# A change to a kernel

A Trainium2 kernel in Tile. Each change is traced through the code before it is run; then its result is given, and at the end why.

## The inputs

From the reference program:

~~~python
kernel_name = 'mk_conv_seq_d4_conv_nchw192_388dd7'
~~~

The reference program's inputs, by name, type and shape:

~~~text
x: float32 [4, 192, 64, 64]
L0_conv_ln_g: float32 [192]
L0_conv_ln_b: float32 [192]
L0_conv_m1_in_w: float32 [768, 192]
L0_conv_m1_conv_w: float32 [384, 4]
L0_conv_m1_conv_b: float32 [384]
L0_conv_m1_x_w: float32 [44, 384]
L0_conv_m1_dt_w: float32 [384, 12]
L0_conv_m1_dt_b: float32 [384]
L0_conv_m1_A_log: float32 [384, 16]
L0_conv_m1_D: float32 [384]
L0_conv_m1_out_w: float32 [192, 384]
L0_conv_m2_in_w: float32 [768, 192]
L0_conv_m2_conv_w: float32 [384, 4]
L0_conv_m2_conv_b: float32 [384]
L0_conv_m2_x_w: float32 [44, 384]
L0_conv_m2_dt_w: float32 [384, 12]
L0_conv_m2_dt_b: float32 [384]
L0_conv_m2_A_log: float32 [384, 16]
L0_conv_m2_D: float32 [384]
L0_conv_m2_out_w: float32 [192, 384]
L1_conv_ln1_g: float32 [192]
L1_conv_ln1_b: float32 [192]
L1_conv_in_proj_w: float32 [768, 192]
L1_conv_conv1d_w: float32 [384, 1, 3]
L1_conv_conv1d_b: float32 [384]
L1_conv_x_proj_w: float32 [44, 384]
L1_conv_dt_proj_w: float32 [384, 12]
L1_conv_dt_proj_b: float32 [384]
L1_conv_A_log: float32 [384, 16]
L1_conv_Dskip: float32 [384]
L1_conv_out_proj_w: float32 [192, 384]
L1_conv_dw_w: float32 [192, 1, 3, 3]
L1_conv_bn_g: float32 [192]
L1_conv_bn_b: float32 [192]
L1_conv_bn_mean: float32 [192]
L1_conv_bn_var: float32 [192]
L1_conv_ln2_g: float32 [192]
L1_conv_ln2_b: float32 [192]
L1_conv_mlp_w1: float32 [768, 192]
L1_conv_mlp_b1: float32 [768]
L1_conv_mlp_w2: float32 [192, 768]
L1_conv_mlp_b2: float32 [192]
L2_conv_w1: float32 [48, 192]
L2_conv_gamma: float32 [48]
L2_conv_beta: float32 [48]
L2_conv_running_mean: float32 [48]
L2_conv_running_var: float32 [48]
L2_conv_w2: float32 [1728, 48]
L2_conv_b2: float32 [1728]
L2_conv_bias: float32 [192]
L3_conv_norm1_g: float32 [192]
L3_conv_norm1_b: float32 [192]
L3_conv_w_sed: float32 [16, 192, 192]
L3_conv_proj_w: float32 [192, 192]
L3_conv_proj_b: float32 [192]
L3_conv_norm2_g: float32 [192]
L3_conv_norm2_b: float32 [192]
L3_conv_fc1_w: float32 [192, 768]
L3_conv_fc1_b: float32 [768]
L3_conv_fc2_w: float32 [768, 192]
L3_conv_fc2_b: float32 [192]
~~~

## The kernel

This version passes the check below. Parts that the changes do not touch are left out, as marked.

~~~python
# ... lines 1 to 5 stand in the diff
import concourse.tile as tile
from concourse import mybir
from concourse._compat import with_exitstack
from concourse.bass_utils import run_bass_kernel_spmd
from concourse.masks import make_identity
F32 = mybir.dt.float32
AF = mybir.ActivationFunctionType
ALU = mybir.AluOpType
AX = mybir.AxisListType
PSUM = bass.MemoryType.PSUM
DRAM = bass.MemoryType.DRAM
NB = 4
C = 192
CP = 96
HW = 64
L = HW * HW
DI = 384
ND = DI // 128
NS = 16
RK = 12
HID = 768
NH = HID // 128
T = 512
NT = L // T
NQ = 12
EPS = 1e-5
WIN = 4
# ... lines 33 to 45 stand in the diff
    def add(self, name, a):
        shape = a.shape[1:]
        n = int(np.prod(shape))
        assert a.shape[0] == self.parts
        self.at[name] = (self.width, shape)
        self.arrays.append(a.reshape(self.parts, n))
        self.width += n
    def array(self):
        return np.ascontiguousarray(np.concatenate(self.arrays, axis=1))
    def views(self, t):
        out = {}
        for name, (at, shape) in self.at.items():
            v = t[:, at : at + int(np.prod(shape))]
            if len(shape) == 2:
                v = v.rearrange("p (a b) -> p a b", a=shape[0])
            elif len(shape) == 3:
                v = v.rearrange("p (a b c) -> p a b c", a=shape[0], b=shape[1])
            out[name] = v
        return out
def chunked(a, p):
    a = a.reshape((a.shape[0] // p, p) + a.shape[1:])
    return np.moveaxis(a, 0, 1)
# ... lines 68 to 74 stand in the diff
            return x
        h = len(x) // 2
        return np.concatenate([conj(x[:h]), -x[h:]])
    def mult(a, b):
        n = len(a)
        if n == 1:
            return a * b
        h = n // 2
        a1, a2, b1, b2 = a[:h], a[h:], b[:h], b[h:]
        return np.concatenate(
            [mult(a1, b1) - mult(conj(b2), a2), mult(b2, a1) + mult(a2, conj(b1))]
# ... lines 86 to 91 stand in the diff
        self.ready = [0] * n
        self.now = 0
    def add(self, lane, gen):
        self.lanes[lane].append(gen)
    def tick(self):
        self.now += 1
        for n, lane in enumerate(self.lanes):
            if lane and self.now >= self.ready[n]:
                try:
                    self.ready[n] = self.now + next(lane[0])
                except StopIteration:
                    lane.popleft()
    def until(self, done):
        while not done():
            self.tick()
    def drain(self):
        self.until(lambda: not any(self.lanes))
class Piece:
    def __init__(self, pe=0.0, wait=0, after=(), burst=False, bank=False, lock=False):
        self.pe, self.wait, self.after, self.burst = pe, wait, after, burst
        self.bank, self.lock = bank, lock
class Behind:
    BANKS = 2
    def __init__(self, psum, tile, act, dve, lanes=4):
        self.psum, self.tile, self.act, self.dve = psum, tile, act, dve
        self.lanes = [deque() for _ in range(lanes)]
        self.says = [None] * lanes
        self.ready = [0] * lanes
        self.now, self.held, self.budget, self.pending = 0, 0, 0.0, []
        self.locked = False
    def add(self, lane, gen, said=None):
        self.lanes[lane].append((gen, said or Piece(1.7, bank=True)))
    def bank(self, shape, name):
        self.held += 1
        return self.psum.tile(shape, F32, name=name, tag="mm")
    def later(self, fn, dve=False, bank=True):
        done = [False]
        self.pending.append((self.now + (self.dve if dve else self.act), fn, done, bank))
        return done
    def issue(self, everything=False):
        keep = []
        for entry in self.pending:
# ... lines 134 to 138 left out
            else:
                keep.append(entry)
        self.pending = keep
    def try_lane(self, n, edge, force=False, idle=True):
        lane = self.lanes[n]
        if not lane:
            return None
        if self.says[n] is None:
            self.says[n] = lane[0][1]
            self.ready[n] = self.now + self.says[n].wait
# ... lines 149 to 153 left out
        if not force and (self.now < self.ready[n] or (p.burst and not edge)):
            return None
        self.locked |= p.lock
        try:
            said = next(lane[0][0])
            self.says[n] = said
            self.ready[n] = self.now + said.wait
        except StopIteration:
            lane.popleft()
            self.says[n] = None
        return p
    def tick(self, edge):
        self.now += 1
        self.issue()
        self.budget = min(self.budget + self.tile, self.tile)
        n = 0
        while n < len(self.lanes):
            p = self.try_lane(n, edge, idle=self.budget > 0)
            if p is None:
                n += 1
                continue
            self.budget -= p.pe
            if p.burst:
                edge = False
            if p.pe:
                n = 0
    def force(self, until):
        while not until():
            self.now += 1
            self.issue(True)
            if not any(self.try_lane(n, True, True) for n in range(len(self.lanes))):
                assert until() or self.pending, "stuck"
    def drain(self):
        self.force(lambda: not any(self.lanes) and not self.pending)
class NormT:
    FIRST = dict(pe=1.7, bank=True)
    def __init__(self, nc, const, work, behind):
        self.nc, self.work, self.behind = nc, work, behind
        self.mean_w = const.tile([CP, CP], F32, name="mean_w")
        nc.vector.memset(self.mean_w, 1.0 / C)
# ... lines 194 to 199 left out
    def run(self, x, g, b, d, which):
# ... lines 201 to 205 left out
        h = behind.later(
            lambda: nc.vector.tensor_tensor(
                d, x, mean.unsqueeze(1).broadcast_to([CP, 2, T]), ALU.subtract
# ... lines 209 to 211 left out
        yield Piece(after=[h], wait=3, lock=True)
        sq = self.work.tile([CP, 2, T], F32, name="ln_sq", bufs=1)
        nc.scalar.activation(sq, d, AF.Square)
        yield Piece(2.5, wait=2, bank=True)
        var = behind.bank([128, nq], "var")
        for q in range(nq):
            for k in range(2):
                nc.tensor.matmul(
                    var[:, q : q + 1],
                    sq[:, k, bass.ts(q, 128)],
# ... lines 222 to 226 left out
        rs = self.work.tile([128, nq], F32, name="ln_rs", tag=f"ln_rs{which}", bufs=1)
# ... lines 228 to 231 left out
        yield Piece(1.3, after=[h], wait=4, bank=True)
# ... lines 233 to 241 left out
        h = behind.later(
            lambda: nc.vector.tensor_tensor(
                d, d, rb.unsqueeze(1).broadcast_to([CP, 2, T]), ALU.mult
# ... lines 245 to 247 left out
        yield Piece(after=[h], wait=3)
        for k in range(2):
            nc.scalar.activation(
                d[:, k, :], d[:, k, :], AF.Identity, scale=g[:, k : k + 1], bias=b[:, k : k + 1]
            )
class MlpT:
    def __init__(self, nc, work, w1, b1, w2, behind):
        self.nc, self.work, self.w1, self.b1, self.w2 = nc, work, w1, b1, w2
        self.behind = behind
    def run(self, x, taken, last):
        nc, behind = self.nc, self.behind
        made = []
        for m in range(NH):
# ... lines 261 to 269 left out
            made.append(
# ... lines 271 to 277 left out
        yield Piece(after=made, burst=True)
        nc.scalar.activation(h, h, AF.Gelu)
        for k in range(2):
# ... lines 281 to 292 left out
            h_last = behind.later(lambda k=k, ps=ps: last(k, ps), dve=True)
        yield Piece(after=[h_last])
# ... lines 295 to 300 left out
class Mamba:
    def __init__(
        self, nc, name, taps, ins, const, work, psum_y, psum_a, dram, ident, ex, behind, shared=()
    ):
        self.behind, self.y_free, self.shared = behind, True, shared
        self.nc, self.name, self.taps, self.ex = nc, name, taps, ex
        self.work, self.psum_y, self.psum_a = work, psum_y, psum_a
        self.dram = dram
# ... lines 309 to 333 left out
    def front(self, xn, first, u):
        nc, K, behind = self.nc, self.taps, self.behind
        raw = self.work.tile([128, ND, K - 1 + T], F32, name="raw", bufs=1)
        if first:
            nc.gpsimd.memset(self.halo, 0.0)
        nc.gpsimd.tensor_copy(raw[:, :, 0 : K - 1], self.halo)
        def project(e, to):
            ps = behind.bank([128, T], "ps_in")
            for k in range(2):
                nc.tensor.matmul(
                    ps, self.in_w[:, k, bass.ts(e, 128)], xn[:, k, :], start=(k == 0), stop=(k == 1)
                )
            return behind.later(lambda: nc.scalar.copy(to, ps))
        made = []
        for d in range(ND):
            yield Piece(1.7, bank=True)
            made.append(project(d, raw[:, d, K - 1 :]))
        halves = []
        for d in range(ND):
            for j in range(K):
                if j % 2 == 0:
                    yield Piece(1.7 if j < K - 1 else 0.85, bank=j == 0, after=made + u["free"][:1])
# ... lines 356 to 362 left out
            halves.append(
# ... lines 364 to 370 left out
        yield Piece(after=halves, burst=True)
        nc.scalar.activation(xc, xc, AF.Silu)
        yield Piece(2.6, bank=True, wait=2)
        ps = behind.bank([RK + 2 * NS, T], "ps_x")
# ... lines 375 to 393 left out
        yield Piece(after=halves, burst=True)
# ... lines 395 to 402 left out
        yield Piece(1.7, bank=True, after=u["free"][1:])
        u["rows"] = rows
        z = u["z"] = self.work.tile([128, ND, T], F32, name="z", bufs=2)
        made = []
# ... lines 407 to 411 left out
        yield Piece(after=made, burst=True)
        nc.scalar.activation(z, z, AF.Silu)
        u["silu"] = True
    def load(self, u, pair, i):
        t = u["rows", pair, i] = self.work.tile([128, 4, T], F32, name=("dtE", "dtxE")[i], bufs=2)
        for j in range(4):
            row = 128 * (pair // 2) + 32 * j + 16 * (pair % 2)
# ... lines 419 to 421 left out
    def spread(self, u, o):
        B = u["B", o] = self.psum_a.tile([128, T], F32, name=f"B{o}", bufs=1)
# ... lines 424 to 430 left out
            v = self.work.tile([128, T], F32, name=f"{n}{o}", bufs=2 if n == "C" else 1)
# ... lines 432 to 436 left out
    def product(self, u, k):
        apart = k in self.shared
        if apart:
            h = self.work.tile([128, 4, T], F32, name="h_apart", bufs=2)
        else:
            h = self.work.tile([128, 4, T], F32, name="h", bufs=3)
        engine, B = (self.nc.gpsimd, "Bs") if apart else (self.nc.vector, "B")
        engine.tensor_tensor(
            h, u["rows", k // 2, 1], u[B, k % 2].unsqueeze(1).broadcast_to([128, 4, T]), ALU.mult
        )
        u["h", k] = h
# ... lines 448 to 462 left out
    def read(self, u, k):
# ... lines 464 to 471 left out
    def sum(self, u, k):
        i, h = k % 4, u.pop(("h", k))
        if i == 0:
            u["ys"] = self.psum_y.tile([128, T], F32, name="y")
        for j in range(4):
            self.nc.tensor.matmul(
                u["ys"][32 * j : 32 * j + 32, :],
                self.ex.gather[:, i // 2, :],
                h[:, j, :],
                start=(i == 0),
                stop=(i == 3 and not self.shared),
                skip_group_check=bool(self.shared),
            )
        if i == 3 and self.shared:
            c = k // 4
            self.nc.tensor.matmul(
                u["ys"],
                self.skip_w[:, c, :],
                u["xc"][:, c, :],
                start=False,
                stop=True,
                skip_group_check=True,
            )
# ... lines 495 to 508 left out
class Scans:
    AHEAD = 2
# ... lines 511 to 517 left out
    def at(self, i, fn):
        self.due.setdefault(i, []).append(fn)
    def tile(self, i):
        n, r = divmod(i, 4 * NQ)
        return self.units[n][0], self.units[n][1], r // 4, r % 4
    def run(self):
        n = len(self.units) * 4 * NQ
        m, u, _, _ = self.tile(0)
# ... lines 526 to 544 left out
    def step(self, i, n):
        m, u, k, j = self.tile(i)
        _, _, first, before, after = self.units[i // (4 * NQ)]
# ... lines 548 to 551 left out
        to = i + (12 if k % 2 else 8)
        if j == 0 and to < n:
            m2, u2, k2, _ = self.tile(to)
# ... lines 555 to 560 left out
        if j == 1 and k >= NQ - 2 and i + 8 < n:
            m2, u2, _, _ = self.tile(i + 8)
            m2.spread(u2, k - (NQ - 2))
            self.behind.budget -= 0.85
        if j == 2 and i + 6 < n:
            m2, u2, k2, _ = self.tile(i + 6)
# ... lines 567 to 569 left out
        if j == 3:
            self.behind.force(lambda: ("C", k % 2) in u)
            m.read(u, k)
            if k >= NQ - 2 and i + 8 < n:
                m2, u2, _, _ = self.tile(i + 8)
                self.behind.add(0, m2.spread_C(u2, k - (NQ - 2)), Piece(0.85, bank=True))
            if i + 1 < n:
                m2, u2, k2, _ = self.tile(i + 1)
# ... lines 578 to 597 left out
    def sum(self, m, u, k):
        m.sum(u, k)
        self.behind.budget -= 1.06
def two_mambas(tc, x, gb_ap, m_ins, ex_aps, out):
    nc = tc.nc
    nq = T // 128
    with ExitStack() as ctx:
        const = ctx.enter_context(tc.tile_pool(name="l0_const", bufs=1))
        work = ctx.enter_context(tc.tile_pool(name="l0_work", bufs=2))
        dram = ctx.enter_context(tc.tile_pool(name="l0_dram", bufs=3, space=DRAM))
        psum = ctx.enter_context(tc.tile_pool(name="l0_mm", bufs=2, space=PSUM))
        psum_y = ctx.enter_context(tc.tile_pool(name="l0_y", bufs=1, space=PSUM))
        psum_a = ctx.enter_context(tc.tile_pool(name="l0_a", bufs=1, space=PSUM))
# ... lines 611 to 628 left out
        def norm(u):
# ... lines 630 to 642 left out
            nc.gpsimd.tensor_tensor(shift, mv[:, :, 0], rs, ALU.mult)
            nc.gpsimd.tensor_scalar(shift, shift, -1.0, None, ALU.mult)
            yield Piece(wait=3)
            xs = work.tile([128, nq, C], F32, name="xs", bufs=1)
            for q in range(nq):
                nc.scalar.activation(
                    xs[:, q, :], xt[:, q, :], AF.Identity, scale=rs[:, q : q + 1], bias=shift[:, q : q + 1]
# ... lines 650 to 653 left out
            for k in range(2):
# ... lines 655 to 660 left out
                h = behind.later(
                    lambda k=k, ps=ps: nc.scalar.activation(
                        xT[:, k, :], ps, AF.Identity, scale=gb[:, k, 0:1], bias=gb[:, k, 1:2]
# ... lines 664 to 666 left out
            u["normed"][0] = True
        def front(u, i):
            yield from mambas[i].front(u["xT"], u["t"] == 0, u[i])
        def back(u):
            o = work.tile([128, nq, C], F32, name="o", bufs=2)
            made = []
            for q in range(nq):
                yield Piece(2.6, bank=True, wait=0 if q else 2)
                ps = behind.bank([128, C], "ps_out")
# ... lines 676 to 694 left out
                made.append(behind.later(lambda q=q, ps=ps: nc.scalar.copy(o[:, q, :], ps)))
            mambas[0].y_free = mambas[1].y_free = True
            yield Piece(after=made)
            u["added"][0] = True
            rows = out[u["b"], bass.ts(u["t"], T), :]
            nc.sync.dma_start(rows.rearrange("(q p) c -> p q c", p=128), o)
        units = [{"b": bi, "t": t, 0: {}, 1: {}, "added": [False], "normed": [False]} for bi in range(NB) for t in range(NT)]
        stream = []
        for n, u in enumerate(units):
            following = units[n + 1] if n + 1 < len(units) else None
            def before(i, n=n, u=u, following=following):
                if i == 0 and following:
                    load(following)
                    last = [units[n - 1]["added"]] if n else []
                    behind.add(3, norm(following), Piece(wait=3, after=last))
                if following:
                    behind.add(1, front(following, i), Piece(after=[following["normed"]]))
            for i in range(2):
                stream.append(
                    (
# ... lines 715 to 718 left out
                        (lambda u=u: behind.add(2, back(u), Piece())) if i else (lambda: None),
                    )
                )
        with tc.manual_schedule():
            load(units[0])
            behind.add(3, norm(units[0]), Piece())
            for i in range(2):
                behind.add(1, front(units[0], i), Piece(after=[units[0]["normed"]]))
            Scans(nc, stream, behind).run()
            behind.drain()
def mamba_block(tc, x, p96, p96_ap, p128, p128_ap, m_in, ex_aps, out, sums):
    nc = tc.nc
    with ExitStack() as ctx:
        const = ctx.enter_context(tc.tile_pool(name="l1_const", bufs=1))
        work = ctx.enter_context(tc.tile_pool(name="l1_work", bufs=2))
        dram = ctx.enter_context(tc.tile_pool(name="l1_dram", bufs=3, space=DRAM))
        psum = ctx.enter_context(tc.tile_pool(name="l1_mm", bufs=2, space=PSUM))
        psum_y = ctx.enter_context(tc.tile_pool(name="l1_y", bufs=1, space=PSUM))
        psum_a = ctx.enter_context(tc.tile_pool(name="l1_a", bufs=1, space=PSUM))
# ... lines 738 to 746 left out
        mamba = Mamba(
            nc, "m", 3, m_in, const, work, psum_y, psum_a, dram, ln.ident, ex, behind
# ... lines 749 to 754 left out
        nc.vector.tensor_tensor(bn_s, bn_s, w["bn_g"], ALU.mult)
        nc.vector.tensor_tensor(bn_t, bn_s, w["bn_mean"], ALU.mult)
        nc.vector.tensor_tensor(bn_t, w["bn_b"], bn_t, ALU.subtract)
# ... lines 758 to 771 left out
        def norm(u):
            xn = u["xn"] = work.tile([CP, 2, T], F32, name="xn", bufs=1)
            yield from ln.run(u["x"], w["ln1_g"], w["ln1_b"], xn, 1)
        def front(u):
            yield from mamba.front(u["xn"], u["t"] == 0, u["m"])
        def back(u):
# ... lines 778 to 780 left out
            inside = slice(1, HW + 1)
# ... lines 782 to 788 left out
            made = []
            for k in range(2):
# ... lines 791 to 800 left out
                made.append(
# ... lines 802 to 812 left out
            yield Piece(after=made)
# ... lines 814 to 818 left out
        def tail(b, t):
            s = strips[b, t]
            x2 = work.tile([CP, 2, T], F32, name="x2", bufs=2)
            made = []
            for k in range(2):
# ... lines 824 to 836 left out
                made.append(
                    behind.later(
                        lambda k=k, ps=ps: nc.scalar.activation(
# ... lines 840 to 842 left out
                            scale=bn_s[:, k : k + 1],
# ... lines 844 to 847 left out
            yield Piece(after=made, burst=True)
            nc.scalar.activation(x2, x2, AF.Gelu)
# ... lines 850 to 856 left out
            xn = work.tile([CP, 2, T], F32, name="xn2", tag="xn2", bufs=1)
            yield from ln.run(x2, w["ln2_g"], w["ln2_b"], xn, 2)
            units[b * NT + t]["past"][0] = True
            taken[0] = [False]
            behind.add(3, end(b, t, x2, xn, taken[0]), Piece(1.7, bank=True, wait=2))
        def end(b, t, x2, xn, taken):
            def last(k, ps):
# ... lines 864 to 872 left out
            yield from mlp.run(xn, taken, last)
# ... lines 874 to 883 left out
        for n, u in enumerate(units):
# ... lines 885 to 890 left out
        def after(n):
            u = units[n]
            b, t = u["b"], u["t"]
            behind.add(0, back(u), Piece(after=[units[n - 3]["past"]] if n > 2 else ()))
            first = [u["done"]] + ([units[n - 3]["ended"]] if n > 2 else [])
            for t2 in ([t - 1] if t else []) + ([t] if t == NT - 1 else []):
                behind.add(2, tail(b, t2), Piece(2.6, bank=True, after=first, wait=2))
        stream = [
            (mamba, u["m"], u["t"] == 0, lambda n=n: before(n), lambda n=n: after(n))
            for n, u in enumerate(units)
        ]
        with tc.manual_schedule():
            for u in units[:3]:
                load(u)
            behind.add(1, norm(units[0]))
            behind.add(1, front(units[0]), Piece())
            behind.add(1, norm(units[1]))
            Scans(nc, stream, behind).run()
            behind.drain()
def conv_and_windows(tc, x, sums, packs, aps, out):
    nc = tc.nc
    half, ALL = (slice(0, 64), slice(64, 128)), slice(0, 128)
    W = slice(0, NWIN)
    with ExitStack() as ctx:
        ctx.enter_context(tc.manual_schedule())
        const = ctx.enter_context(tc.tile_pool(name="l2_const", bufs=1))
# ... lines 917 to 923 stand in the diff
            return packs[name].views(t)
        w = pack("b48", nc.scalar) | pack("b96", nc.scalar) | pack("bv", nc.sync)
        def load(b, i2):
            img = work.tile([128, 3, WIN * WIN, 2, HW + 2], F32, name="img", bufs=1)
            nc.gpsimd.memset(img[:, :, :, :, 0 : HW + 2 : HW + 1], 0.0)
            if i2 == 0:
                nc.gpsimd.memset(img[:, 0:2, 0, 0, 1 : HW + 1], 0.0)
            for c, parts, ch, a in PIECES:
                rows = x[b, ch, :].rearrange("p (r i c) -> p r i c", i=WIN, c=HW)
                for v in range(2):
                    i = 2 * i2 + a - 1 + v
                    dst = img[parts, c, :, v, 1 : HW + 1]
                    if i < 0:
                        nc.sync.dma_start(dst[:, 1:, :], rows[:, :-1, WIN - 1, :])
                    else:
                        nc.sync.dma_start(dst, rows[:, :, i, :])
            return img
        def weights():
            eps = const.tile([128, 1], F32, name="eps")
            nc.vector.memset(eps, EPS)
            bn_s = const.tile([C // 4, 1], F32, name="bn_s")
            bn_t = const.tile([C // 4, 1], F32, name="bn_t")
            nc.scalar.activation(bn_s, w["var"], AF.Sqrt, bias=eps[: C // 4, :])
            nc.vector.reciprocal(bn_s, bn_s)
            nc.vector.tensor_tensor(bn_s, bn_s, w["gamma"], ALU.mult)
            nc.vector.tensor_tensor(bn_t, bn_s, w["mean"], ALU.mult)
            nc.vector.tensor_tensor(bn_t, w["beta"], bn_t, ALU.subtract)
# ... lines 951 to 955 left out
            ps = bank("ps_se")[: C // 4, 0, :NB]
# ... lines 957 to 960 left out
            se = const.tile([C // 4, NB], F32, name="se")
            nc.scalar.activation(se, ps, AF.Relu, scale=bn_s, bias=bn_t)
            wt = const.tile([128, 3, 4, NB], F32, name="wt")
            w2 = work.tile([C // 4, 4, 3, 128], F32, name="w2", tag="hid", bufs=1)
            nc.scalar.dma_start(w2, aps["se_w2"])
            ps = bank("ps_wt")[:, 0, : 3 * 4 * NB].rearrange("p (c j b) -> p c j b", c=3, j=4)
            for c in range(3):
                for j in range(4):
                    nc.tensor.matmul(
                        ps[:, c, j, :], w2[:, j, c, :], se, start=True, stop=True
                    )
            nc.vector.tensor_tensor(
                wt, ps, w["b2"].unsqueeze(3).broadcast_to([128, 3, 4, NB]), ALU.add
            )
            return eps, wt
        def bank(name):
            return psum.tile([128, 2, T], F32, name=name, tag="mm")
# ... lines 978 to 1017 stand in the diff
            nc.scalar.activation(rs, var[:, :, W], AF.Sqrt, bias=eps)
            nc.vector.reciprocal(rs, rs)
# ... lines 1020 to 1037 stand in the diff
                        at = j + tap % 3
                        src = img[:, c, :, tap // 3, at : at + HW - 3 : WIN]
                        wk = wt[:, c, tap, b : b + 1]
                        if tap == 3:
# ... lines 1042 to 1143 stand in the diff
                    for s, p, cols in sides:
                        nc.tensor.matmul(
                            ps[p], w["fc2_w"][:, m, cols], h[:, m, s, :], start=(m == 0), stop=(m == NH - 1)
                        )
                nc.vector.scalar_tensor_tensor(
                    o[:, c, :, j::WIN],
                    ps.rearrange("p (r c) -> p r c", c=HW // WIN),
                    w["fc2_b"][:, c : c + 1],
                    x3[:, c, :].rearrange("p (r c) -> p r c", c=HW // WIN),
# ... lines 1153 to 1177 stand in the diff
    dram = ctx.enter_context(tc.tile_pool(name="images", bufs=1, space=DRAM))
    x1 = dram.tile([NB, L * C], F32, name="x1")
    x2 = dram.tile([NB, C, L], F32, name="x2")
    keep = ctx.enter_context(tc.tile_pool(name="keep", bufs=1))
    sums = keep.tile([CP, 2, NB * NT], F32, name="sums")
    def m_ins(name):
        return packs[name], aps[name], aps[f"{name}_in_w"], aps[f"{name}_dt_w"]
    two_mambas(
        tc,
        aps["x"],
        aps["ln_gb"],
        [m_ins("m1"), m_ins("m2")],
        (aps["spread"], aps["gather"]),
        x1.rearrange("b (t c) -> b t c", c=C),
    )
    mamba_block(
# ... lines 1194 to 1196 left out
        aps["a96"],
        packs["a128"],
        aps["a128"],
        m_ins("m"),
        (aps["spread"], aps["gather"]),
# ... lines 1202 to 1204 left out
    conv_and_windows(tc, x2, sums, packs, aps, out)
def scan_order(a):
    a = a.reshape(ND, 4, 2, 16, 2, 8)
    return a.transpose(3, 5, 0, 2, 4, 1).reshape(128, NQ, 4)
def scan_matrices():
    spread = np.zeros((RK + 2 * NS, 4, 16, 8), np.float32)
# ... lines 1211 to 1213 left out
    gather = np.zeros((16, 8, 2, 2, 16), np.float32)
# ... lines 1215 to 1217 left out
    return spread.reshape(RK + 2 * NS, 4, 128), gather.reshape(128, 2, 32)
def laid_out(inputs):
    arrays, packs = {}, {}
    def mamba(name, in_w, conv_w, conv_b, x_w, dt_w, dt_b, A_log, D, out_w):
# ... lines 1222 to 1230 left out
        ):
            p.add(n, a if n == "A_log" else chunked(a, 128))
        arrays[f"{name}_in_w"] = chunked(in_w.T, CP)
        arrays[f"{name}_dt_w"] = dt_w.T
# ... lines 1235 to 1240 left out
    arrays["x"] = inputs["x"].reshape(NB, L, C)
    ln = np.stack([inputs["L0_conv_ln_g"], inputs["L0_conv_ln_b"]], axis=1)
    arrays["ln_gb"] = chunked(ln, CP)
    i = {k[len("L1_conv_") :]: v for k, v in inputs.items() if k.startswith("L1_conv_")}
    mamba(
        "m",
        i["in_proj_w"],
        i["conv1d_w"].reshape(DI, -1),
# ... lines 1249 to 1257 left out
    for n in ("ln1_g", "ln1_b", "bn_g", "bn_b", "bn_mean", "bn_var", "ln2_g", "ln2_b"):
        p.add(n, chunked(i[n], CP))
    p.add("dw", chunked(i["dw_w"].reshape(C, 9), CP))
    p.add("w1", chunked(i["mlp_w1"].T, CP))
    p.add("b2", chunked(i["mlp_b2"], CP))
    p = packs["a128"] = Pack(128)
    p.add("b1", chunked(i["mlp_b1"], 128))
    p.add("w2", chunked(i["mlp_w2"].T, 128))
    i = {k[len("L2_conv_") :]: v for k, v in inputs.items() if k.startswith("L2_conv_")}
    i |= {k[len("L3_conv_") :]: v for k, v in inputs.items() if k.startswith("L3_conv_")}
    p = packs["b48"] = Pack(C // 4)
    for n, k in (
        ("gamma", "gamma"),
        ("beta", "beta"),
        ("mean", "running_mean"),
        ("var", "running_var"),
    ):
        p.add(n, i[k].reshape(C // 4, 1))
    arrays["se_w2"] = paired(i["w2"].reshape(C, 9, C // 4)[:, :4]).transpose(3, 2, 1, 0)
    p = packs["b96"] = Pack(CP)
    p.add("w1", chunked(i["w1"].T, CP))
    p = packs["bv"] = Pack(128)
    p.add("b2", paired(i["b2"].reshape(C, 9)[:, :4]))
    for n in ("bias", "norm1_g", "norm1_b", "proj_b", "norm2_g", "norm2_b", "fc2_b"):
# ... lines 1282 to 1297 stand in the diff
    return {n: np.ascontiguousarray(a) for n, a in arrays.items()}, packs
def kernel(**inputs):
    inputs = {k: np.asarray(v) for k, v in inputs.items()}
    arrays, packs = laid_out(inputs)
    nc = bacc.Bacc("TRN2", target_bir_lowering=False, num_devices=1)
    aps, feeds = {}, {}
    for n, a in arrays.items():
        feeds[f"in_{n}"] = a
        aps[n] = nc.dram_tensor(
            f"in_{n}", a.shape, mybir.dt.from_np(a.dtype), kind="ExternalInput"
        ).ap()
    out = nc.dram_tensor("out_0", (NB, C, HW, HW), F32, kind="ExternalOutput").ap()
    with tile.TileContext(nc) as tc:
        program(tc, aps, packs, out)
    r = run_bass_kernel_spmd(nc, [feeds], core_ids=[0])
    return r.results[0]["out_0"]
~~~

## The check

Each version is built for the chip and then run in the instruction-level simulator with its race detector on. The run must end, and the outputs must be finite and agree with the reference within bounds. A version can fail by a data race, a semaphore race, a deadlock, NaN or inf, wrong values, a read of memory that it has not written, or a refusal by the build. The simulator fills memory that was never written with NaN and refuses most reads of bytes that still belong to an earlier tile. Tile gives a tile its slot at its first write; tiles of one tag take their slots in the order in which the code first writes them, while other ready work may be reordered; a deadlock over slots is found when the kernel is built. The race detector takes semaphore waits and drains, with what follows from them, as order. Queue order serves between TensorE's matmuls and transposes, except in the row-tile case below; on another engine it does not order a compute instruction's write after an earlier compute instruction's read, whatever the distance. It also counts as data races, when nothing orders them, two engines on one PSUM bank and 32-partition quadrant, reads included; two matmuls from different row tiles of one tiling mode into one bank and quadrant; and two Pool instructions in which different Q7 cores both read or both write the same 16 partitions, the cores being counted from each operand's start partition. A wait on an engine's compute instruction covers its earlier compute instructions. Most reads of SBUF or PSUM bytes last written under another tensor's name are refused, padding included.

## Change 1, to the kernel above

~~~diff
--- before.py
+++ after.py
@@ -1,5 +1,6 @@
 from collections import deque
 from contextlib import ExitStack
+from itertools import zip_longest
 import numpy as np
 import concourse.bacc as bacc
 import concourse.bass as bass
@@ -33,13 +34,15 @@
 NPOS = WIN * WIN
 NWIN = L // NPOS
 NP = NPOS // 2
-AHEAD = 2
+XW, X3 = 3, 3
 PIECES = (
     (0, slice(0, 128), slice(0, 128), 0),
     (1, slice(0, 64), slice(128, 192), 0),
-    (1, slice(64, 128), slice(0, 64), 1),
-    (2, slice(0, 128), slice(64, 192), 1),
+    (1, slice(64, 128), slice(128, 192), 1),
+    (2, slice(0, 128), slice(0, 128), 1),
 )
+X_SIGNS = "--+-++-+-+----++"
+W_SIGNS = "------------+-+-"
 class Pack:
     def __init__(self, parts):
         self.parts, self.arrays, self.at, self.width = parts, [], {}, 0
@@ -68,7 +71,7 @@
 def position(g, a):
     return 8 * (g // WIN) + WIN * a + g % WIN
 def paired(a):
-    return np.moveaxis(np.concatenate([a, a]).reshape((3, 128) + a.shape[1:]), 0, 1)
+    return np.stack([a[:128], np.concatenate([a[128:], a[128:]]), a[:128]], axis=1)
 def sedenion_signs():
     def conj(x):
         if len(x) == 1:
@@ -86,6 +89,15 @@
         )
     eye = np.eye(16)
     return [[int(mult(eye[i], eye[i ^ k])[k]) for k in range(16)] for i in range(16)]
+def near_convolution():
+    sign = sedenion_signs()
+    a, b = ([1 if v == "+" else -1 for v in text] for text in (X_SIGNS, W_SIGNS))
+    s, rest = [], []
+    for k in range(16):
+        row = [sign[i][k] * a[i] * b[i ^ k] for i in range(16)]
+        s.append(1 if sum(row) >= 0 else -1)
+        rest.append([i for i in range(16) if row[i] != s[k]])
+    return a, b, s, rest
 class Lanes:
     def __init__(self, n):
         self.lanes = [deque() for _ in range(n)]
@@ -917,7 +929,7 @@
         work = ctx.enter_context(tc.tile_pool(name="l2_work", bufs=2))
         dram = ctx.enter_context(tc.tile_pool(name="l2_dram", bufs=NP, space=DRAM))
         psum = ctx.enter_context(tc.tile_pool(name="l2_mm", bufs=2, space=PSUM))
-        psum_s = ctx.enter_context(tc.tile_pool(name="l2_sed", bufs=4, space=PSUM))
+        psum_s = ctx.enter_context(tc.tile_pool(name="l2_sed", bufs=2, space=PSUM))
         def pack(name, engine):
             t = const.tile([packs[name].parts, packs[name].width], F32, name=f"t_{name}")
             engine.dma_start(t, aps[name])
@@ -978,40 +990,55 @@
         first = load(0, 0)
         eps, wt = weights()
         w |= pack("bw", nc.scalar)
-        sed = []
-        for g in range(NP):
-            sed.append(const.tile([128, 3, 2 * C], F32, name=f"sed{g}"))
-            nc.scalar.dma_start(sed[g], aps["sed"][g])
+        sed = const.tile([128, 2, 16, C], F32, name="sed")
+        for i in range(2):
+            nc.scalar.dma_start(sed[:, i], aps["sed"][:, i])
         ones = const.tile([128, 1, 128], F32, name="ones")
         nc.vector.memset(ones, 1.0 / C)
-        ones = ones.broadcast_to([128, 3, 128])
-        turned = const.tile([128, 2], F32, name="turned")
-        for i, n in enumerate(("norm1_g", "norm1_b")):
-            for p, sign in zip(half, (1.0, -1.0)):
-                nc.vector.tensor_scalar_mul(turned[p, i : i + 1], w[n][p, 1:2], sign)
-        lanes = Lanes(4)
-        signs = sedenion_signs()
+        ones = ones.broadcast_to([128, 2, 128])
+        x_sign, w_sign, y_sign, rest = near_convolution()
+        flip = const.tile([128, 1], F32, name="flip")
+        twice = const.tile([128, 2], F32, name="twice")
+        for p, v in zip(half, (1.0, -1.0)):
+            nc.vector.memset(flip[p, :], v)
+            for i in range(2):
+                nc.vector.memset(twice[p, i : i + 1], v * (2.0 - 4.0 * i))
+        norm1 = {}
+        for g in range(NP):
+            key = x_sign[position(g, 0)], x_sign[position(g, 1)]
+            if key not in norm1:
+                norm1[key] = const.tile([128, 2, 3], F32, name=f"norm1_{len(norm1)}")
+                for i, n in enumerate(("norm1_g", "norm1_b")):
+                    for c, p, _, a in PIECES:
+                        nc.vector.tensor_scalar_mul(
+                            norm1[key][p, i, c : c + 1], w[n][p, c : c + 1], float(key[a])
+                        )
+        xh = const.tile([128, NP + 2, 3, NWIN], F32, name="xh")
+        at = list(range(NP))
+        spare = deque(range(NP, NP + 2))
+        w_main = const.tile([128, 16, C], F32, name="w_main")
+        w_side = const.tile([128, NP, C], F32, name="w_side")
+        lanes = Lanes(5)
         def each(outs, wt, v, cols):
             for start in (True, False):
                 for k in range(2):
                     c, p = (2 * k, ALL) if start else (1, half[k])
                     nc.tensor.matmul(
-                        outs[k], wt[p, c, cols[k]], v[p, c, :], start=start, stop=not start
+                        outs[k], wt[p, c % 2, cols[k]], v[p, c, :], start=start, stop=not start
                     )
         def full(ps):
             return [ps[:, k, W] for k in range(2)]
         def affine(o, v, g, b):
             nc.scalar.activation(o, v, AF.Identity, scale=g, bias=b)
-        def normed(v, which):
+        def normed(v, which, sq):
             mean = bank("mean")
             each(full(mean), ones, v, [ALL, ALL])
             d = work.tile([128, 3, NWIN], F32, name=f"d{which}", bufs=1)
             nc.vector.tensor_tensor(d[:, 0::2, :], v[:, 0::2, :], mean[:, :, W], ALU.subtract)
             for k, p in enumerate(half):
                 nc.vector.tensor_tensor(d[p, 1, :], v[p, 1, :], mean[p, k, W], ALU.subtract)
-            sq = work.tile([128, 3, NWIN], F32, name=f"sq{which}", bufs=1)
             nc.scalar.activation(sq, d, AF.Square)
-            yield 5
+            yield 3
             var = bank("var")
             each(full(var), ones, sq, [ALL, ALL])
             rs = work.tile([128, 2, NWIN], F32, name="rs", bufs=2)
@@ -1020,18 +1047,19 @@
             nc.gpsimd.tensor_tensor(d[:, 0::2, :], d[:, 0::2, :], rs, ALU.mult)
             for k, p in enumerate(half):
                 nc.gpsimd.tensor_tensor(d[p, 1, :], d[p, 1, :], rs[p, k, :], ALU.mult)
-            yield 12
+            yield 6
             return d
-        xw, xn, stored, outs = {}, {}, {}, {}
-        added, ready, closed = set(), set(), set()
+        xn, kept, stored, outs = {}, {}, {}, {}
+        read, ready, projected, through, closed = set(), set(), set(), set(), set()
+        turned, back = set(), set()
         def prepare(b):
             for g in range(NP):
                 i2, j = divmod(g, WIN)
                 if j == 0:
                     img = first if b == i2 == 0 else load(b, i2)
-                while b and g >= AHEAD and (b - 1, g - AHEAD) not in added:
+                while g >= XW and (b, g - XW) not in read:
                     yield 1
-                v = xw[b, g] = work.tile([128, 3, NWIN], F32, name="xw", bufs=NP + AHEAD)
+                v = work.tile([128, 3, NWIN], F32, name="xw", bufs=XW)
                 for c in range(3):
                     for tap in (3, 0, 1, 2):
                         o = v[:, c, :].rearrange("p (r c) -> p r c", c=HW // WIN)
@@ -1042,102 +1070,202 @@
                             affine(o, src, wk, w["bias"][:, c : c + 1])
                         else:
                             nc.vector.scalar_tensor_tensor(o, src, wk, o, ALU.mult, ALU.add)
-                        yield 2
-                lanes.add(3, first_norm(b, g))
-        def first_norm(b, g):
-            d = yield from normed(xw[b, g], 1)
+                        yield 1
+                kept[b, g] = dram.tile([128, 3, NWIN], F32, name="kept", bufs=2 * NP)
+                nc.sync.dma_start(kept[b, g], v)
+                lanes.add(3, first_norm(b, g, v))
+        def first_norm(b, g, v):
+            sq = work.tile([128, 3, NWIN], F32, name="sq", bufs=1)
+            d = yield from normed(v, 1, sq)
+            read.add((b, g))
             if b == 0:
-                t = xn[b, g] = work.tile([128, 4, NWIN], F32, name="xn", bufs=NP)
+                t = xn[b, g] = work.tile([128, 3, NWIN], F32, name="xn", bufs=NP)
             else:
-                t = work.tile([128, 4, NWIN], F32, name="xo", bufs=1)
+                t = sq
+            n = norm1[x_sign[position(g, 0)], x_sign[position(g, 1)]]
             for c in range(3):
-                affine(t[:, c, :], d[:, c, :], w["norm1_g"][:, c : c + 1], w["norm1_b"][:, c : c + 1])
-            affine(t[:, 3, :], d[:, 1, :], turned[:, 0:1], turned[:, 1:2])
+                affine(t[:, c, :], d[:, c, :], n[:, 0, c : c + 1], n[:, 1, c : c + 1])
             if b:
-                stored[b, g] = dram.tile([128, 4, NWIN], F32, name="ahead")
+                stored[b, g] = dram.tile([128, 3, NWIN], F32, name="ahead", bufs=NP)
                 nc.sync.dma_start(stored[b, g], t)
             ready.add((b, g))
         def fetch(b):
             for g in range(NP):
-                t = xn[b, g] = work.tile([128, 4, NWIN], F32, name="xn", bufs=NP)
+                t = xn[b, g] = work.tile([128, 3, NWIN], F32, name="xn", bufs=NP)
                 nc.sync.dma_start(t, stored.pop((b, g)))
-        def terms(k, side):
-            out, at = [], position(k, side)
-            for i in range(NP):
-                s = [signs[position(i, a)][at] for a in range(2)]
-                out += [(i, 0, 0, s[0]), (i, 1, 1 if s[0] == s[1] else 3, s[0]), (i, 2, 2, s[1])]
-            return sorted(out, key=lambda t: -t[3])
+        def butterfly(engine, s, d, a, b):
+            engine.tensor_tensor(s, a, b, ALU.add)
+            engine.tensor_tensor(d, a, b, ALU.subtract)
+        def walsh_weights():
+            for j in range(16):
+                if w_sign[j] > 0:
+                    nc.scalar.activation(sed[:, :, j, :], sed[:, :, j, :], AF.Copy, scale=-1.0)
+            def split(v, bit):
+                return v.rearrange("p (h e l) -> p e h l", e=2, l=bit * C)
+            one, two = (xh[:, 4 * i : 4 * i + 4].rearrange("p a b c -> p (a b c)") for i in range(2))
+            for i in range(2):
+                src = sed[:, i].rearrange("p j c -> p (j c)")
+                for bit, dst in ((8, one), (2, two), (1, one), (4, w_main.rearrange("p j c -> p (j c)"))):
+                    a = split(src, bit)
+                    for e, op in enumerate((ALU.add, ALU.subtract)):
+                        p, o = ALL, split(dst, bit)[:, e]
+                        if i and bit == 4:
+                            p, o = half[e], w_side[half[e]].rearrange("p (h l) c -> p h (l c)", h=2)
+                        nc.gpsimd.tensor_tensor(o, a[p, 0], a[p, 1], op)
+                        yield 1
+                    src = dst
+            turned.add("weights")
+        def both(v, to):
+            swapped = work.tile([128, NWIN], F32, name="swapped", bufs=2)
+            for k in range(2):
+                nc.scalar.copy(swapped[half[k], :], v[half[1 - k], 1, :])
+            butterfly(nc.vector, to[:, 0, :], to[:, 2, :], v[:, 0, :], v[:, 2, :])
+            nc.vector.scalar_tensor_tensor(
+                to[:, 1, :], v[:, 1, :], flip, swapped, ALU.mult, ALU.add
+            )
+        def across():
+            n = 0
+            for bit in (4, 2, 1):
+                for a in range(NP):
+                    if a & bit:
+                        continue
+                    s, d = at[a], at[a | bit]
+                    to = spare.popleft()
+                    engine = nc.gpsimd if n % 3 == 1 else nc.vector
+                    butterfly(engine, xh[:, to], xh[:, d], xh[:, s], xh[:, d])
+                    at[a] = to
+                    spare.append(s)
+                    n += 1
+                    yield 1
+        def forward(b):
+            for g in range(NP):
+                both(xn[b, g], xh[:, at[g]])
+                yield 1
+            yield from across()
+            turned.add(b)
+        def inverse(b):
+            yield from across()
+            for g in range(NP):
+                to, old = spare.popleft(), at[g]
+                both(xh[:, old], xh[:, to])
+                at[g] = to
+                spare.append(old)
+                back.add((b, g))
+                yield 1
+        def parts():
+            ps = psum_s.tile([128, 2, T], F32, name="sed_ps")
+            ends = [ps[:, k, W] for k in range(2)]
+            sides = [ps[half[k], k, NWIN:] for k in range(2)]
+            return ps, ends, sides
+        main, side = slice(0, 128), slice(128, C)
+        def spectrum(g):
+            v = xh[:, at[g]]
+            ps, ends, sides = parts()
+            for outs, cols in ((ends, main), (sides, side)):
+                for start in (True, False):
+                    for k in range(2):
+                        if start:
+                            wt, x = w_main[:, position(g, k), cols], v[:, 2 * k, :]
+                        else:
+                            wt, x = w_side[half[k], g, cols], v[half[k], 1, :]
+                        nc.tensor.matmul(outs[k], wt, x, start=start, stop=not start)
+                    lanes.tick()
+            for k in (1, 0):
+                nc.scalar.activation(v[half[k], 1, :], sides[k], AF.Copy, scale=-1.0 / 32)
+            nc.scalar.activation(v[:, 0::2, :], ps[:, :, W], AF.Copy, scale=-1.0 / 32)
+        def slots(k):
+            n = [rest[position(k, s)] for s in range(2)]
+            t = [[[i for i in n[s] if i // WIN % 2 == p] for p in range(2)] for s in range(2)]
+            def beside(a, b, last):
+                for i, j in zip_longest(a, b):
+                    yield [(s, v, last) for s, v in ((0, i), (1, j)) if v is not None]
+            first, second = list(beside(t[0][0], t[1][1], True)), list(beside(t[0][1], t[1][0], True))
+            alone = [[(s, i, False)] for s in range(2) for i in n[s]]
+            alone.insert(1, alone.pop(len(n[0])))
+            together = list(beside(n[0], n[1], False))
+            return alone[:2] + first + alone[2:] + second, together[:1] + first + together[1:] + second
         def product(b, k):
             y = work.tile([128, 3, NWIN], F32, name="y", bufs=2)
-            for m, sides in enumerate(
-                (
-                    [(0, ALL, slice(0, 128))],
-                    [(0, half[0], slice(128, 192)), (1, half[1], slice(192, 256))],
-                    [(1, ALL, slice(256, 384))],
-                )
-            ):
-                ps = psum_s.tile([128, 2, NWIN], F32, name="sed_ps")
-                made = [terms(k, side) for side, _, _ in sides]
-                for n in range(3 * NP):
-                    for t, (_, parts, cols) in zip(made, sides):
-                        i, c, data, sign = t[n]
+            ps, ends, sides = parts()
+            for outs, cols, made in zip((ends, sides), (main, side), slots(k)):
+                left = [sum(s == t[0] for slot in made for t in slot) for s in range(2)]
+                begun = [False, False]
+                for slot in made:
+                    for s, i, last in slot:
+                        g, a = i // (2 * WIN) * WIN + i % WIN, i // WIN % 2
+                        p, c = (half[a], 1) if last else (ALL, 2 * a)
+                        left[s] -= 1
                         nc.tensor.matmul(
-                            ps[parts, int(sign < 0), :],
-                            sed[i ^ k][:, c, cols],
-                            xn[b, i][:, data, :],
-                            start=(n == 0 or t[n - 1][3] != sign),
-                            stop=(n == 3 * NP - 1 or t[n + 1][3] != sign),
+                            outs[s],
+                            sed[p, int(last), i ^ position(k, s), cols],
+                            xn[b, g][p, c, :],
+                            start=not begun[s],
+                            stop=left[s] == 0,
                         )
+                        begun[s] = True
                     lanes.tick()
-                neg = work.tile([128, NWIN], F32, name="neg", bufs=2)
-                nc.scalar.copy(neg, ps[:, 1, :])
-                nc.vector.tensor_tensor(y[:, m, :], ps[:, 0, :], neg, ALU.subtract)
+            lanes.until(lambda: (b, k) in back)
+            v = xh[:, at[k]]
+            for s in (1, 0):
+                nc.vector.tensor_tensor(y[half[s], 1, :], sides[s], v[half[s], 1, :], ALU.add)
+            nc.vector.tensor_tensor(y[:, 0::2, :], ps[:, :, W], v[:, 0::2, :], ALU.add)
             return y
-        def project(b, k, y):
-            yield 3
-            nc.scalar.activation(y, y, AF.Gelu)
-            yield 3
+        def signed_gelu(k, y):
+            s = [y_sign[position(k, a)] for a in range(2)]
+            if s[0] == s[1]:
+                nc.scalar.activation(y, y, AF.Gelu, scale=2.0 * s[0])
+                return
+            for a in range(2):
+                nc.scalar.activation(y[:, 2 * a, :], y[:, 2 * a, :], AF.Gelu, scale=2.0 * s[a])
+            i = int(s[0] < 0)
+            nc.scalar.activation(y[:, 1, :], y[:, 1, :], AF.Gelu, scale=twice[:, i : i + 1])
+        def project(b, k, y, x3):
+            n = b * NP + k
+            yield 2
+            signed_gelu(k, y)
+            yield 2
             ps = bank("ps_proj")
-            x3 = work.tile([128, 3, NWIN], F32, name="x3", bufs=2)
             ends = full(ps)
-            each(ends, w["proj_w"], y, [slice(0, 128), slice(64, 192)])
+            each(ends, w["proj_w"], y, [main] * 2)
             middle = [ps[p, s, NWIN:] for s, p in enumerate(half)]
-            each(middle, w["proj_w"], y, [slice(128, 192), slice(0, 64)])
-            v = xw.pop((b, k))
+            each(middle, w["proj_w"], y, [side] * 2)
             for o, c, p in (
+                (middle[1], 1, half[1]),
                 (middle[0], 1, half[0]),
-                (middle[1], 1, half[1]),
                 (ends[0], 0, ALL),
                 (ends[1], 2, ALL),
             ):
                 nc.vector.scalar_tensor_tensor(
-                    x3[p, c, :], o, w["proj_b"][p, c : c + 1], v[p, c, :], ALU.add, ALU.add
-                )
-            added.add((b, k))
-            yield 5
-            d = yield from normed(x3, 2)
+                    x3[p, c, :], o, w["proj_b"][p, c : c + 1], x3[p, c, :], ALU.add, ALU.add
+                )
+            projected.add(n)
+            yield 3
+            while n > 1 and n - 2 not in through:
+                yield 1
             xn2 = work.tile([128, 3, NWIN], F32, name="xn2", bufs=2)
+            d = yield from normed(x3, 2, xn2)
             for c in range(3):
                 affine(xn2[:, c, :], d[:, c, :], w["norm2_g"][:, c : c + 1], w["norm2_b"][:, c : c + 1])
             lanes.add(1, mlp(b, k, x3, xn2))
         def mlp(b, k, x3, xn2):
             i2, j = divmod(k, WIN)
-            yield 3
+            yield 2
             h = work.tile([128, NH, 2, NWIN], F32, name="hid", bufs=1)
             for m in range(NH):
                 ps = bank("ps_h")
                 each(full(ps), w["fc1_w"], xn2, [bass.ts(m, 128)] * 2)
                 affine(h[:, m], ps[:, :, W], 1.0, w["fc1_b"][:, m : m + 1])
-                yield 3
+                yield 2
+            through.add(b * NP + k)
             nc.scalar.activation(h, h, AF.Gelu)
-            yield 5
+            yield 3
             if j == 0:
                 outs[b, i2] = work.tile([128, 3, HW // WIN, HW], F32, name="o", bufs=1)
             o = outs[b, i2]
             for c, sides in (
-                (0, [(0, ALL, slice(0, 128))]),
-                (2, [(1, ALL, slice(64, 192))]),
-                (1, [(0, half[0], slice(128, 192)), (1, half[1], slice(0, 64))]),
+                (0, [(0, ALL, main)]),
+                (2, [(1, ALL, main)]),
+                (1, [(0, half[0], side), (1, half[1], side)]),
             ):
                 ps = bank("ps_o")[:, 0, W]
                 for m in range(NH):
@@ -1153,25 +1281,32 @@
                     ALU.add,
                     ALU.add,
                 )
-                yield 6
+                yield 2
             if j == WIN - 1:
                 for c, p, ch, a in PIECES:
                     rows = out[b, ch, :, :].rearrange("p (r i) c -> p r i c", i=WIN)
                     nc.sync.dma_start(rows[:, :, 2 * i2 + a, :], o[p, c])
-            closed.add((b, k))
+            closed.add(b * NP + k)
+        lanes.add(4, walsh_weights())
         lanes.add(2, prepare(0))
-        lanes.until(lambda: (0, NP - 1) in ready)
         for b in range(NB):
+            lanes.until(lambda: (b, NP - 1) in ready and "weights" in turned)
             if b:
-                lanes.until(lambda: (b, NP - 1) in ready)
                 fetch(b)
-                lanes.until(lambda: (b - 1, NP - 1) in added and not lanes.lanes[0])
+            lanes.add(4, forward(b))
+            lanes.until(lambda: b in turned)
             if b + 1 < NB:
                 lanes.add(2, prepare(b + 1))
+            for g in range(NP):
+                spectrum(g)
+            lanes.add(4, inverse(b))
             for k in range(NP):
-                if k > 1:
-                    lanes.until(lambda: (b, k - 2) in closed)
-                lanes.add(0, project(b, k, product(b, k)))
+                n = b * NP + k
+                lanes.until(lambda: n < 2 or n - 2 in projected)
+                lanes.until(lambda: n < X3 or n - X3 in closed)
+                x3 = work.tile([128, 3, NWIN], F32, name="x3", bufs=X3)
+                nc.sync.dma_start(x3, kept.pop((b, k)))
+                lanes.add(0, project(b, k, product(b, k), x3))
         lanes.drain()
 @with_exitstack
 def program(ctx, tc, aps, packs, out):
@@ -1282,16 +1417,10 @@
         p.add(n, paired(i[n]))
     p.add("fc1_b", chunked(i["fc1_b"], 128))
     p = packs["bw"] = Pack(128)
-    p.add("proj_w", paired(i["proj_w"]))
-    p.add("fc1_w", paired(i["fc1_w"]))
+    p.add("proj_w", paired(i["proj_w"])[:, :2])
+    p.add("fc1_w", paired(i["fc1_w"])[:, :2])
     p.add("fc2_w", chunked(i["fc2_w"], 128))
-    w_sed = i["w_sed"]
-    arrays["sed"] = np.stack(
-        [
-            chunked(np.block([[w_sed[position(g, a ^ e)] for e in range(2)] for a in range(2)]), 128)
-            for g in range(NP)
-        ]
-    )
+    arrays["sed"] = paired(np.moveaxis(i["w_sed"], 0, 1))[:, :2]
     arrays["spread"], arrays["gather"] = scan_matrices()
     for n, p in packs.items():
         arrays[n] = p.array()
~~~

### Trace

1. Hunks in order.
- `zip_longest` import; `XW, X3 = 3, 3`; `PIECES` and `paired` re-laid (slot 1 holds channels 128:192 for both halves); sign strings; `near_convolution` (host).
- `psum_s` bufs 4 to 2.
- `sed` one tile [128,2,16,192]; `ones` broadcast to 2; new `flip`, `twice`, `norm1`, `xh` [128,10,3,256], `w_main`, `w_side`; five lanes.
- `each` indexes `c % 2`; `normed` takes `sq`.
- `xw` bufs 3, spilled to DRAM `kept`; `first_norm` writes into `sq` for b>0; `xn` has 3 slots.
- New `walsh_weights`, `both`, `across`, `forward`, `inverse`, `parts`, `spectrum`, `slots`; `product`, `project`, `mlp` reworked; main loop; host packs.

2. PSUM space. `mm`: [128,2,512] f32, 2 banks, 2 bufs. `sed_ps`: the same. Total 8 banks, which fits.

3. SBUF of the third phase, bytes per partition. const: `sed` 24576, `xh` 30720, `w_main` 12288, `w_side` 6144, `bw` (384+1536+1152)×4 = 12288, `ones` 512, small packs about 1500: about 88000. work: `img` 3×16×2×66×4 = 25344, `xw` 9216, `d1`/`d2` 6144, `sq` 3072, `rs` 4096, `xn` 24576, `swapped` 2048, `y` 6144, `x3` 9216, `xn2` 6144, `hid` 12288, `o` 12288: 120576. Sum about 208600 against about 208 KiB, so about 4 KiB remain. The small packs are only estimated, since some lines are left out; the printed tiles fit.

4. `walsh_weights`, in-place sign flip. Is `sed` read unflipped elsewhere? `nc.scalar.activation(sed[:, :, j, :], ..., scale=-1.0)` runs for `w_sign[j] > 0`, that is j = 12, 14. Then sed'[j] = -b[j]·W[j] for every j. All readers come after `"weights" in turned`.

5. Algebra. `xn` holds x'[i] = a[i]x[i]. True y[k] = Σ sign·a[i]·b[j]·x'[i](bW)[j], j = i^k, = s[k](conv[k] − 2Σ_rest x'(bW)). `product` accumulates Σ_rest x'·sed' = −Σ_rest. `spectrum` gives X̂·Ŵ' = −16·conv after the inverse; the scale −1/32 turns it into conv/2. The sum times `2.0 * s[a]` is y. `twice` column 0 is (+2, −2), column 1 is (−2, +2), picked by `s[0] < 0`. The signs agree.

6. Walsh over weights. Bits 8, 2, 1, 4 go sed→`one`→`two`→`one`→`w_main`; `one` is 4×3×256 = 3072 = 16×192 elements. For i=1 the last stage writes `w_side[half[e]]`, index h×4+l = g, with e the bit-4 value, equal to a in `position`. Both halves of sed slot 1 hold channels 128:192, so each half is valid. Inputs `a[p,0]`, `a[p,1]` and the output start on one partition. `xh` slots 0 to 7 serve as scratch, then `forward` overwrites `at[g]`; spare slots 8, 9 are written as `to` before any read.

7. `both` and `across`. Slot 1: half 0 gets v0·1 + v1, half 1 gets −v1 + v0, matching slots 0 (sum) and 2 (difference). `nc.scalar.copy(swapped[half[k]], v[half[1-k],1,:])` moves 64 partitions between starts 0 and 64; the Trainium skill page "SBUF — State Buffer" has each operand carry its own start address, so it can be encoded. `across` first trip: s=0, d=4, to=8; add into 8, then `d = s − d` in place; slot 0 becomes spare. The add reads d before the subtract writes it, a dependency Tile tracks on `xh`.

8. `slots(k)` needs `alone[:2]` to cover both sides. That needs both rest lists non-empty; `alone.pop(len(n[0]))` moves side 1's first term to place 1. If `n[1]` were empty the pop would raise; the strings look chosen so that it does not, and the 256 signs are not evaluated here.

9. PSUM flags in `spectrum` and `product`. `ends[k]` is bank k columns 0:256; `sides[k]` is bank k, half k, columns 256:512. The ends group finishes before the sides `start=True`; by the Trainium skill page "PSUM — Partial Sum Buffer" that clears bits, not data, so the ends survive. Each group begins with a full-K matmul with `start`.

10. Row tiles into one bank. In `spectrum` the half-K matmuls go half 0→bank 0, half 1→bank 1. In `product`, `first` pairs (side 0, parity 0) with (side 1, parity 1): row tile 0→bank 0, row tile 64→bank 1. `second` swaps them: row tile 64→bank 0. So bank 0 is written from both row tiles of the 64-row mode. Are they separated? `alone[2:]` (or `together[1:]`) places full-K matmuls between `first` and `second`, a mode change. At the seam from ends to sides, `together[:1]` is full-K too. These matmuls share one accumulation tile, where Tile gives queue order only. Whether the detector takes an interposed full-row matmul as order, the Trainium skill does not say; the check counts only the same tiling mode, and queue order links each half-K matmul to the full-K one between. The gap vanishes only if both rest lists have length 1, or for `together[1:]` length ≤1. Possible race, not shown.

11. Two engines on one bank. `spectrum` evacuates on ScalarE only, `product` on VectorE only, after the last matmul. The read order (1, 0) then both banks is covered by tile dependencies.

12. Slots. `xw` bufs 3: `prepare` waits for `(b, g-3) in read`. For g<3 of b+1, `prepare(b+1)` is added after `(b,7) in ready`, so all earlier readers are issued. `sq` bufs 1: lane 3 is serial, and the previous store DMA is issued before the next Square. `x3` n waits for `n-3 in closed`; its DMA from `kept` is the first write. `xn2` waits for `n-2 in through`, set after the last fc1 read is issued. `y` bufs 2: first written after `n-2 in projected`. `kept` 16 bufs: `prepare(b+1)` starts after all `kept[b-1]` were popped. `ahead` 8 bufs: popped by `fetch(b)` before `prepare(b+1)`. `xn`: `fetch(b)` follows all `product(b-1)` in issue order.

13. `mm` banks (2). `normed` issues mean matmuls and their readers with no yield between; likewise var, `ps_proj`, `ps_h`, `ps_o`. No bank is held across a yield, so no cycle forms.

14. `xh` across batches. `forward(b+1)` is added after `product(b,7)` issued its adds from `xh[:, at[7]]`. `inverse` starts after all `spectrum`. In `product`, `at[k]` is read after `(b,k) in back`; later `both` calls write `to` from spares, which are old slots, never a finished `at[k]`. `sed_ps` is held across `lanes.until`, but lane 4 uses no PSUM.

15. `normed(x3, 2, xn2)` squares into `xn2`, var matmuls read it, the affine overwrites it: a tracked write after read. `each` with `c % 2` takes slot 0 for both sides, correct under the new `paired`. `img` memset `img[:, 0:2, 0, 0, ...]` still covers pieces with a=0 (slots 0, 1); the a=1 half is overwritten by its DMA. Output rows use `ch` of the new `PIECES`.

16. Weighing. No certain fault was found. The riskiest access is the pair of row tiles writing one bank in `product`, closed by the full-K terms in `alone[:2] + first + alone[2:] + second`. Next come the narrow SBUF margin and the Pool read-then-write in `butterfly`. The forecast is a pass, with a race as the main alternative.

Verdict before the run: it passes the check (chance of passing: 60 in 100).

### Result

The version failed with a data race.

~~~text
PsumBankConflict: PSUM bank conflict (core 0): PE WRITE(sed_ps_46535) and the earlier PE WRITE(sed_ps_46535) both use PSUM bank 6, partitions 0-31, and nothing orders them: the earlier instruction is PE instruction #12265 and engine PE is only synchronized with PE instructions through #12239. PSUM collision: two Tensor Engine matmuls from different row tiles (stationary operands at SBUF partitions 0 and 64, tiling mode 64x64) write the same PSUM bank quadrant (partitions 0-63 and 0-63) without ordering. The PE array runs different row tiles of one tiling mode concurrently; on trn2 this is NRT error 1004 (PSUM_COLLISION) at 4 or more fp32 columns per matmul and silently wrong sums at 1-2 columns.
Prior Instruction I-46623 :  PE Matmult out=[dt.float32@sed_ps_46535_set+256:[[1024, 64], [1, 256]]] in=[dt.float32@xn_45570_set+256:[[768, 64], [1, 256]], dt.float32@sed_45175_set+4736:[[6144, 64], [1, 64]]] start_tensor_calc=False stop_tensor_calc=False tile_size=(64, 64) tile_position=(0, 0) 
Current Instruction I-46634 :  PE Matmult out=[dt.float32@sed_ps_46535_set+256:[[1024, 64], [1, 256]]] in=[dt.float32@xn_45284_set+49408:[[768, 64], [1, 256]], dt.float32@sed_45175_set+397760:[[6144, 64], [1, 64]]] start_tensor_calc=False stop_tensor_calc=False tile_size=(64, 64) tile_position=(64, 0) 
~~~

## Trying a fix

Step 10 found it. At k = 3, `sides[0]` in bank 6 of `sed_ps_46535` takes I-46623 (i = 11, row tile 0), then I-46634 (i = 4, row tile 64); the full-K matmuls between were not counted as order. Each row tile needs its own PSUM tile per side.

~~~diff
--- before.py
+++ after.py
@@ -1184,9 +1184,12 @@
             alone.insert(1, alone.pop(len(n[0])))
             together = list(beside(n[0], n[1], False))
-            return alone[:2] + first + alone[2:] + second, together[:1] + first + together[1:] + second
+            return alone[:2] + first, alone[2:] + second, together[:1] + first, together[1:] + second
         def product(b, k):
             y = work.tile([128, 3, NWIN], F32, name="y", bufs=2)
             ps, ends, sides = parts()
-            for outs, cols, made in zip((ends, sides), (main, side), slots(k)):
+            ps2, ends2, sides2 = parts()
+            for outs, cols, made in zip(
+                (ends, ends2, sides, sides2), (main, main, side, side), slots(k)
+            ):
                 left = [sum(s == t[0] for slot in made for t in slot) for s in range(2)]
                 begun = [False, False]
@@ -1207,7 +1210,8 @@
             lanes.until(lambda: (b, k) in back)
             v = xh[:, at[k]]
-            for s in (1, 0):
-                nc.vector.tensor_tensor(y[half[s], 1, :], sides[s], v[half[s], 1, :], ALU.add)
-            nc.vector.tensor_tensor(y[:, 0::2, :], ps[:, :, W], v[:, 0::2, :], ALU.add)
+            for part, mid, other in ((ps, sides, v), (ps2, sides2, y)):
+                for s in (1, 0):
+                    nc.vector.tensor_tensor(y[half[s], 1, :], mid[s], other[half[s], 1, :], ALU.add)
+                nc.vector.tensor_tensor(y[:, 0::2, :], part[:, :, W], other[:, 0::2, :], ALU.add)
             return y
         def signed_gelu(k, y):
~~~

`first` now uses row tile 0 in bank 0 and 64 in bank 1 of one tile; `second` uses the reverse in another. Ends and sides agree. All sixteen rest lists hold 4 to 8 terms, so each region starts full-K. PSUM stays at 8 banks; both `sed_ps` slots are held per product, and their earlier readers are already issued. Later batches and the final values remain untested, so a hidden second fault is the main risk. Chance of passing: 74 in 100.

The patched version passed the check.

The patched version passed, though it was not run on a chip. It cures the fault: in each `sed_ps` tile a bank now takes half-K terms from one row half. "Each row tile needs its own PSUM tile per side" is too strong, as a semaphore wait would also serve. Given up: a product takes both `sed_ps` slots, so the matmuls of the next must wait until VectorE has read the first of the two tiles, and VectorE adds three more sums. The split for `main` was not tested alone.

## Why change 1 failed

The rule is stated in the check and in the message: two matmuls from different row tiles of one tiling mode may not write one PSUM bank and quadrant unless a semaphore wait or a drain, or what follows from one, orders them; queue order does not count between them, and the full-K matmuls in between were not counted as order.

Before the change, `product` used all 128 rows in every matmul, so no two row tiles could meet in a bank.

The message gives NRT error 1004 on trn2 for such writes at 4 or more fp32 columns per matmul, and the reported pair writes 256. The failing version was not run on a chip.

The trace in hindsight. Step 10 found the place: "So bank 0 is written from both row tiles of the 64-row mode." It then assumed that order passes through the middle instruction: "queue order links each half-K matmul to the full-K one between". The check's wording excludes queue order across row tiles and makes no exception for instructions in between. "The gap vanishes only if" tested the wrong condition, since the conflict was raised with the gap present.

Step 16 turned "Possible race, not shown" into "closed by the full-K terms in `alone[:2] + first + alone[2:] + second`". That is the `main` list; the reported pair is in the `side` list. The message does not say why the `main` pass was not reported first.

The byte sums of step 3 recount correctly. The Pool `butterfly` also stands in the patched version.

To carry over. When a change adds matmuls that use only part of the rows, from different start partitions, list the bank and quadrant that each row tile writes. If two row tiles of one tiling mode share them and no semaphore wait or drain orders the later write after the earlier one, expect the check to report a conflict, even with full-row matmuls issued in between.
